# A change to a kernel

A Trainium2 kernel in raw Bass. Each change is traced through the code before it is run; then its result is given, and at the end why.

## The inputs

From the reference program:

~~~python
kernel_name = 'mk_dlrm_tower_d1_rec_r8_3f83d3'
~~~

The reference program's inputs, by name, type and shape:

~~~text
dense_ctx: float32 [1024, 16]
ids: int32 [1024, 32]
tbl_0: float32 [12500, 64]
tbl_1: float32 [125000, 64]
tbl_2: float32 [125000, 64]
tbl_3: float32 [1250, 64]
tbl_4: float32 [1250, 64]
tbl_5: float32 [125000, 64]
tbl_6: float32 [1000, 64]
tbl_7: float32 [1250, 64]
tbl_8: float32 [12500, 64]
tbl_9: float32 [12500, 64]
tbl_10: float32 [12500, 64]
tbl_11: float32 [1000, 64]
tbl_12: float32 [1250, 64]
tbl_13: float32 [1250, 64]
tbl_14: float32 [1250, 64]
tbl_15: float32 [12500, 64]
tbl_16: float32 [1000, 64]
tbl_17: float32 [1000, 64]
tbl_18: float32 [1250, 64]
tbl_19: float32 [1000, 64]
tbl_20: float32 [1000, 64]
tbl_21: float32 [1000, 64]
tbl_22: float32 [1000, 64]
tbl_23: float32 [1250, 64]
tbl_24: float32 [12500, 64]
tbl_25: float32 [1250, 64]
tbl_26: float32 [1250, 64]
tbl_27: float32 [12500, 64]
tbl_28: float32 [1250, 64]
tbl_29: float32 [1250, 64]
tbl_30: float32 [1000, 64]
tbl_31: float32 [1000, 64]
W_top1: float32 [208, 512]
b_top1: float32 [512]
W_top2: float32 [512, 256]
b_top2: float32 [256]
W_top3: float32 [256, 1]
L0_rec_W1: float32 [128, 1024]
L0_rec_b1: float32 [128]
L0_rec_W2: float32 [128, 2048]
L0_rec_b2: float32 [128]
~~~

## The kernel

This version passes the check below.

~~~python
from contextlib import ExitStack
import concourse.bass as bass
from concourse import mybir
F32 = mybir.dt.float32
BF16 = mybir.dt.bfloat16
I32 = mybir.dt.int32
U32 = mybir.dt.uint32
ALU = mybir.AluOpType
ACT = mybir.ActivationFunctionType
AX_X = mybir.AxisListType.X
P = 128
FIELDS = 32
D = 64
NB = 1024
TILES = NB // P
DD = 4
N = DD * P
PER_TILE = D // DD
CHUNKS = TILES * PER_TILE
HID = 64
CIN = 128
DENSE = 16
TOP1, TOP2 = 512, 256
PARTS = 3
YS, XS = 4, 4
BETA = (31, 30, 16, 13)
B16 = 2
RING = 10
L2G = 4
PER = 3 * L2G + YS + 1 + L2G
MT1, MT2 = TOP1 // P, TOP2 // P
HALF = 512
def first_product(c):
    return c * PER + YS + 1
def dlrm_tower(nc, dense, ids, tables, W_top1, b_top1, W_top2, b_top2, W_top3,
               W1a, W1b, b1, W2, b2, identity, select, out):
    with ExitStack() as ctx:
        def sb(name, shape, dt=F32):
            return ctx.enter_context(nc.sbuf_tensor(name, shape, dt))
        def sem(name):
            return ctx.enter_context(nc.semaphore(name))
        idx = sb("idx", [P, TILES, FIELDS], I32)
        emb = sb("emb", [P, FIELDS, TILES * D])
        ident = sb("ident", [P, P])
        sel32 = sb("sel32", [PARTS * FIELDS, YS + 1, P])
        sel = sb("sel", [PARTS * FIELDS, YS + 1, P], BF16)
        identb = sb("identb", [P, P], BF16)
        w1t = sb("w1t", [P, YS + 1, CIN])
        w2t = sb("w2t", [P, YS * XS, CIN])
        w1s = sb("w1s", [P, YS, CIN])
        bias1 = sb("bias1", [P, 1])
        bias2 = sb("bias2", [P, 1])
        parts = sb("parts", [P, DD, PARTS, FIELDS], BF16)
        rest = sb("rest", [P, DD, FIELDS])
        stack = sb("stack", [PARTS * FIELDS, 2, N], BF16)
        bsb = sb("bsb", [P, 2, N])
        work = sb("work", [P, (RING + 2 * XS) * N])
        prod = work[:, 0:RING * N].rearrange("p (r n) -> p r n", n=N)
        xr = work[:, RING * N:].rearrange("p (c a n) -> p c a n", c=2, a=XS)
        p16 = sb("p16", [P, N])
        d1 = sb("d1", [P, N])
        d2 = sb("d2", [P, N])
        z1 = sb("z1", [P, TILES * N])
        z2 = sb("z2", [P, TILES * N])
        za = sb("za", [P, NB])
        zb = sb("zb", [P, NB])
        wt1 = sb("wt1", [P, 2, TOP1])
        wt2 = sb("wt2", [P, MT1, TOP2])
        wt3 = sb("wt3", [P, MT2])
        bt1 = sb("bt1", [P, MT1])
        bt2 = sb("bt2", [P, MT2])
        ysb = sb("ysb", [1, NB])
        flat = emb[:, :, :].rearrange("p f n -> p (f n)")
        h1 = flat[:, 0:MT1 * NB].rearrange("p (m n) -> p m n", m=MT1)
        h2 = flat[:, MT1 * NB:(MT1 + MT2) * NB].rearrange("p (m n) -> p m n", m=MT2)
        ybank = ctx.enter_context(nc.psum_tensor("ybank", [P, YS + 1, N], F32))
        misc = ctx.enter_context(nc.psum_tensor("misc", [P, N], F32))
        acc2 = ctx.enter_context(nc.psum_tensor("acc2", [P, 2, N], F32))
        misc_b = misc[:, :].bitcast(BF16)
        def ytile(j, parity):
            return ybank[:, YS if j == 0 and parity else j, :]
        s_idx = sem("s_idx")
        s_const = sem("s_const")
        s_w = sem("s_w")
        s_top = sem("s_top")
        s_gath = [sem(f"s_gath{t}") for t in range(TILES)]
        s_rows = sem("s_rows")
        s_zero = sem("s_zero")
        s_cast = sem("s_cast")
        s_w1 = sem("s_w1")
        s_hi = sem("s_hi")
        s_rest = sem("s_rest")
        s_mid = sem("s_mid")
        s_parts = sem("s_parts")
        s_tp = sem("s_tp")
        s_stack = sem("s_stack")
        s_bgen = sem("s_bgen")
        s_b = sem("s_b")
        s_y = sem("s_y")
        s_prod = sem("s_prod")
        s_used = sem("s_used")
        s_x = sem("s_x")
        s_shuf = sem("s_shuf")
        s_d1 = sem("s_d1")
        s_d2 = sem("s_d2")
        s_z1 = sem("s_z1")
        s_z2 = sem("s_z2")
        s_zf = sem("s_zf")
        s_mm = sem("s_mm")
        s_act = sem("s_act")
        s_out = sem("s_out")
        block = ctx.enter_context(nc.Block())
        @block.sync
        def _(sp):
            sp.dma_start(idx[:, :, :], ids.rearrange("(t p) f -> p t f", p=P)).then_inc(s_idx, 16)
            sp.dma_start(ident[:, :], identity).then_inc(s_const, 16)
            sp.dma_start(sel32[:, :, :], select.rearrange("p (j n) -> p j n", n=P)).then_inc(s_const, 16)
            sp.dma_start(w1t[:, :, :], W1a.rearrange("p (t o) -> p t o", o=CIN)).then_inc(s_w, 16)
            sp.dma_start(w1s[:, :, :], W1b.rearrange("p (t o) -> p t o", o=CIN)).then_inc(s_w, 16)
            sp.dma_start(w2t[:, :, :], W2.rearrange("p (t o) -> p t o", o=CIN)).then_inc(s_w, 16)
            sp.dma_start(bias1[:, :], b1).then_inc(s_w, 16)
            sp.dma_start(bias2[:, :], b2).then_inc(s_w, 16)
            sp.wait_ge(s_zero, 3)
            z_rows = HID + CIN
            sp.dma_start(wt1[HID:P, 0, :], W_top1[0:HID, :]).then_inc(s_top, 16)
            sp.dma_start(wt1[:, 1, :], W_top1[HID:z_rows, :]).then_inc(s_top, 16)
            sp.dma_start(wt1[0:DENSE, 0, :], W_top1[z_rows:z_rows + DENSE, :]).then_inc(s_top, 16)
            sp.dma_start(wt2[:, :, :], W_top2.rearrange("(k p) n -> p k n", p=P)).then_inc(s_top, 16)
            sp.dma_start(wt3[:, :], W_top3).then_inc(s_top, 16)
            sp.dma_start(bt1[:, :], b_top1).then_inc(s_top, 16)
            sp.dma_start(bt2[:, :], b_top2).then_inc(s_top, 16)
            sp.dma_start(za[0:DENSE, :], dense).then_inc(s_top, 16)
            for t in range(TILES):
                sp.wait_ge(s_gath[t], 16 * FIELDS)
                sp.sem_inc(s_rows, PER_TILE)
            sp.wait_ge(s_act, 2 * (MT1 + MT2 + 1))
            sp.dma_start(out.rearrange("b o -> o b"), ysb[0:1, :]).then_inc(s_out, 16)
            sp.wait_ge(s_out, 16)
        @block.gpsimd
        def _(pool):
            pool.wait_ge(s_idx, 16)
            for t in range(TILES):
                for f in range(FIELDS):
                    nc.gpsimd.indirect_dma_start(
                        emb[:, f, t * D:(t + 1) * D], None, tables[f],
                        bass.IndirectOffsetOnAxis(idx[:, t, f:f + 1].bitcast(U32), 0)).then_inc(s_gath[t], 16)
        def transpose_parts(pe, c):
            pe.wait_ge(s_parts, c + 1)
            for dd in range(DD):
                last = nc.tensor.transpose(misc_b[0:PARTS * FIELDS, dd * P:(dd + 1) * P],
                                           parts[:, dd, :, :].rearrange("p k f -> p (k f)"), identb[:, :])
            last.then_inc(s_tp, 1)
        def make_y(j, parity):
            nc.tensor.matmul(ytile(j, parity), sel[:, j, :], stack[:, parity, :],
                             start=True, stop=True).then_inc(s_y, 1)
        def make_b(pe, c, parity):
            pe.wait_ge(s_stack, c + 1)
            nc.tensor.matmul(misc[:, :], sel[:, YS, :], stack[:, parity, :],
                             start=True, stop=True).then_inc(s_bgen, 1)
        def layer1(pe, c, before):
            pe.wait_ge(s_b, c + 1)
            for j in range(YS):
                pe.wait_ge(s_prod, before + j + 1)
                nc.tensor.matmul(misc[:, :], w1t[:, j, :], prod[:, (12 + j) % RING, :],
                                 start=(j == 0), stop=False).then_inc(s_used, 1)
            pe.wait_ge(s_prod, before + YS + 1)
            nc.tensor.matmul(misc[:, :], w1t[:, YS, :], p16[:, :], start=False, stop=True).then_inc(s_used, 1)
        def layer2_group(pe, c, parity, j, slot, before, start, stop):
            for a in range(XS):
                pe.wait_ge(s_prod, before + a + 1)
                nc.tensor.matmul(acc2[:, parity, :], w2t[:, j * XS + a, :], prod[:, (slot + a) % RING, :],
                                 start=(start and a == 0), stop=(stop and a == XS - 1)).then_inc(s_used, 1)
        @block.tensor
        def _(pe):
            pe.wait_ge(s_const, 32)
            pe.wait_ge(s_w, 16 * 5)
            pe.wait_ge(s_w1, 2)
            pe.wait_ge(s_cast, 2)
            transpose_parts(pe, 0)
            make_b(pe, 0, 0)
            for j in range(YS):
                make_y(j, 0)
            layer1(pe, 0, 0)
            pe.wait_ge(s_x, 2)
            pe.wait_ge(s_d1, 1)
            transpose_parts(pe, 1)
            def iteration(c, parity, last1=False, last2=False, start2=True):
                at = first_product(c)
                if start2:
                    pe.wait_ge(s_d2, c - 1)
                layer2_group(pe, c, parity, 1, 0, at, True, False)
                if not last1:
                    make_b(pe, c + 1, 1 - parity)
                    make_y(0, 1 - parity)
                    pe.wait_ge(s_prod, at + L2G)
                    make_y(1, 1 - parity)
                layer2_group(pe, c, parity, 2, L2G, at + L2G, False, False)
                if not last1:
                    pe.wait_ge(s_prod, at + 2 * L2G)
                    make_y(2, 1 - parity)
                layer2_group(pe, c, parity, 3, 2 * L2G, at + 2 * L2G, False, False)
                if not last1:
                    pe.wait_ge(s_prod, at + 3 * L2G)
                    make_y(3, 1 - parity)
                    layer1(pe, c + 1, at + 3 * L2G)
                skip = 0 if last1 else YS + 1
                layer2_group(pe, c, parity, 0, 3 * L2G + YS, at + 3 * L2G + skip, False, True)
                if not last2:
                    pe.wait_ge(s_x, 2 * c + 4)
                    pe.wait_ge(s_d1, c + 2)
                    transpose_parts(pe, c + 2)
            iteration(0, 0, start2=False)
            iteration(1, 1, start2=False)
            with pe.Fori(2, CHUNKS - 3, 2) as c:
                iteration(c, 0)
                iteration(c + 1, 1)
            iteration(CHUNKS - 2, 0, last2=True)
            iteration(CHUNKS - 1, 1, last1=True, last2=True)
            pe.wait_ge(s_top, 16 * 8)
            n = 0
            for half in range(NB // HALF):
                cols = slice(half * HALF, (half + 1) * HALF)
                pe.wait_ge(s_zf, 2 * (half + 1))
                for m in range(MT1):
                    if n >= YS:
                        pe.wait_ge(s_act, n - YS + 1)
                    for k, z in enumerate((za, zb)):
                        last = nc.tensor.matmul(ybank[:, n % YS, :], wt1[:, k, m * P:(m + 1) * P], z[:, cols],
                                                start=(k == 0), stop=(k == 1))
                    last.then_inc(s_mm, 1)
                    n += 1
                for m in range(MT2):
                    pe.wait_ge(s_act, n)
                    for k in range(MT1):
                        last = nc.tensor.matmul(ybank[:, n % YS, :], wt2[:, k, m * P:(m + 1) * P],
                                                h1[:, k, cols], start=(k == 0), stop=(k == MT1 - 1))
                    last.then_inc(s_mm, 1)
                    n += 1
                pe.wait_ge(s_act, n)
                for k in range(MT2):
                    last = nc.tensor.matmul(ybank[0:1, n % YS, :], wt3[:, k:k + 1], h2[:, k, cols],
                                            start=(k == 0), stop=(k == MT2 - 1))
                last.then_inc(s_mm, 1)
                n += 1
        def chunk_rows(c):
            return emb[:, :, bass.ds(c * DD, DD)].rearrange("p f d -> p d f")
        def split_high(act, c):
            act.wait_ge(s_rows, c + 1)
            act.wait_ge(s_tp, c)
            nc.scalar.copy(parts[:, :, 0, :], chunk_rows(c)).then_inc(s_hi, 1)
        def split_middle(act, c):
            act.wait_ge(s_rest, c + 1)
            nc.scalar.copy(parts[:, :, 1, :], rest[:, :, :]).then_inc(s_mid, 1)
        def copy_stack(act, c, parity):
            act.wait_ge(s_tp, c + 1)
            nc.scalar.copy(stack[:, parity, :], misc_b[0:PARTS * FIELDS, 0:N]).then_inc(s_stack, 1)
        def copy_b(act, c, parity):
            act.wait_ge(s_bgen, c + 1)
            nc.scalar.copy(bsb[:, parity, :], misc[:, :]).then_inc(s_b, 1)
        def relu1(act, c, parity, before, first=False):
            act.wait_ge(s_used, before + YS + 1)
            for half in range(2):
                nc.scalar.activation(xr[half * HID:(half + 1) * HID, parity, 0, :], misc[0:HID, :], ACT.Relu,
                                     bias=bias1[0:HID, :]).then_inc(s_x, 1)
            if not first:
                act.wait_ge(s_z1, c)
            nc.scalar.activation(d1[HID:P, :], misc[HID:P, :], ACT.Relu, bias=bias1[HID:P, :]).then_inc(s_d1, 1)
        @block.scalar
        def _(act):
            act.wait_ge(s_const, 32)
            nc.scalar.copy(identb[:, :], ident[:, :]).then_inc(s_cast, 1)
            nc.scalar.copy(sel[:, :, :], sel32[:, :, :]).then_inc(s_cast, 1)
            act.wait_ge(s_w, 16 * 5)
            act.wait_ge(s_rows, 1)
            nc.scalar.copy(parts[:, :, 0, :], emb[:, :, 0:DD].rearrange("p f d -> p d f")).then_inc(s_hi, 1)
            split_middle(act, 0)
            copy_stack(act, 0, 0)
            copy_b(act, 0, 0)
            split_high(act, 1)
            split_middle(act, 1)
            relu1(act, 0, 0, 0, first=True)
            def iteration(c, parity, last1=False, last2=False, first=False):
                at = first_product(c)
                if not last1:
                    copy_stack(act, c + 1, 1 - parity)
                if not last2:
                    split_high(act, c + 2)
                if not last1:
                    copy_b(act, c + 1, 1 - parity)
                if not last2:
                    split_middle(act, c + 2)
                if not last1:
                    relu1(act, c + 1, 1 - parity, at + 3 * L2G)
                act.wait_ge(s_used, at + (PER - YS - 1 if last1 else PER))
                if not first:
                    act.wait_ge(s_z2, c)
                nc.scalar.activation(d2[:, :], acc2[:, parity, :], ACT.Relu, bias=bias2[:, :]).then_inc(s_d2, 1)
            iteration(0, 0, first=True)
            iteration(1, 1)
            with act.Fori(2, CHUNKS - 3, 2) as c:
                iteration(c, 0)
                iteration(c + 1, 1)
            iteration(CHUNKS - 2, 0, last2=True)
            iteration(CHUNKS - 1, 1, last1=True, last2=True)
            act.wait_ge(s_top, 16 * 8)
            n = 0
            for half in range(NB // HALF):
                cols = slice(half * HALF, (half + 1) * HALF)
                for m in range(MT1):
                    act.wait_ge(s_mm, n + 1)
                    nc.scalar.activation(h1[:, m, cols], ybank[:, n % YS, :], ACT.Relu,
                                         bias=bt1[:, m:m + 1]).then_inc(s_act, 1)
                    n += 1
                for m in range(MT2):
                    act.wait_ge(s_mm, n + 1)
                    nc.scalar.activation(h2[:, m, cols], ybank[:, n % YS, :], ACT.Relu,
                                         bias=bt2[:, m:m + 1]).then_inc(s_act, 1)
                    n += 1
                act.wait_ge(s_mm, n + 1)
                nc.scalar.copy(ysb[0:1, cols], ybank[0:1, n % YS, :]).then_inc(s_act, 1)
                n += 1
        def split_rest(dve, c):
            dve.wait_ge(s_hi, c + 1)
            nc.vector.tensor_tensor(rest[:, :, :], chunk_rows(c), parts[:, :, 0, :], ALU.subtract)\
              .then_inc(s_rest, 1)
        def split_low(dve, c):
            dve.wait_ge(s_mid, c + 1)
            nc.vector.tensor_tensor(parts[:, :, 2, :], rest[:, :, :], parts[:, :, 1, :], ALU.subtract)\
              .then_inc(s_parts, 1)
        def products1(dve, c, parity, before, first=False):
            dve.wait_ge(s_b, c + 1)
            for j in range(YS):
                dve.wait_ge(s_y, YS * c + j + 1)
                if not first:
                    dve.wait_ge(s_used, before + j + 1 - RING)
                nc.vector.tensor_tensor(prod[:, (12 + j) % RING, :], ytile(j, parity), bsb[:, parity, :],
                                        ALU.mult).then_inc(s_prod, 1)
            rows = slice(B16 * FIELDS, (B16 + 1) * FIELDS)
            if not first:
                dve.wait_ge(s_used, before + YS + 1 - PER)
            nc.vector.tensor_tensor(p16[0:FIELDS, :], ytile(0, parity)[0:FIELDS, :], bsb[rows, parity, :],
                                    ALU.mult).then_inc(s_prod, 1)
        def products2(dve, c, parity, j, slot, before, back, shuffles=False):
            for a in range(XS):
                if shuffles and a:
                    nc.vector.stream_shuffle(xr[:, parity, a, :], xr[:, parity, 0, :],
                                             [(i + a) % FIELDS for i in range(FIELDS)]).then_inc(s_shuf, 1)
                    dve.wait_ge(s_shuf, c * (XS - 1) + a)
                if back:
                    dve.wait_ge(s_used, before + a + 1 - back)
                nc.vector.tensor_tensor(prod[:, (slot + a) % RING, :], ytile(j, parity), xr[:, parity, a, :],
                                        ALU.mult).then_inc(s_prod, 1)
        def add_z(dve, c, z, d, lo, ready, done):
            dve.wait_ge(ready, c + 1)
            if not isinstance(c, int) or c > 0:
                dve.wait_ge(done, c)
            here = z[lo:P, bass.ds(c // PER_TILE * N, N)]
            nc.vector.tensor_tensor(here, here, d[lo:P, :], ALU.add).then_inc(done, 1)
        @block.vector
        def _(dve):
            nc.vector.memset(p16[:, :], 0.0).then_inc(s_zero, 1)
            nc.vector.memset(za[:, :], 0.0).then_inc(s_zero, 1)
            nc.vector.memset(wt1[:, 0, :], 0.0).then_inc(s_zero, 1)
            nc.vector.memset(z1[:, :], 0.0).then_inc(s_zero, 1)
            nc.vector.memset(z2[:, :], 0.0).then_inc(s_zero, 1)
            dve.wait_ge(s_w, 16 * 5)
            nc.vector.tensor_tensor(w1t[:, 1:YS, :], w1t[:, 1:YS, :], w1s[:, 1:YS, :], ALU.add).then_inc(s_w1, 1)
            nc.vector.tensor_tensor(w1t[:, 0, :], w1t[:, 0, :], w1s[:, 0, :], ALU.add).then_inc(s_w1, 1)
            split_rest(dve, 0)
            split_low(dve, 0)
            dve.wait_ge(s_zero, 5)
            products1(dve, 0, 0, 0, first=True)
            split_rest(dve, 1)
            split_low(dve, 1)
            def iteration(c, parity, last1=False, last2=False, first=False):
                at = first_product(c)
                dve.wait_ge(s_x, 2 * c + 2)
                dve.wait_ge(s_y, YS * c + YS)
                products2(dve, c, parity, 1, 0, at, 0 if first else RING + 1, shuffles=True)
                if not last2:
                    split_rest(dve, c + 2)
                products2(dve, c, parity, 2, L2G, at + L2G, 0 if first else RING)
                if not last2:
                    split_low(dve, c + 2)
                products2(dve, c, parity, 3, 2 * L2G, at + 2 * L2G, RING)
                add_z(dve, c, z1, d1, HID, s_d1, s_z1)
                if not first:
                    add_z(dve, c - 1, z2, d2, 0, s_d2, s_z2)
                if not last1:
                    products1(dve, c + 1, 1 - parity, at + 3 * L2G)
                skip = 0 if last1 else YS + 1
                products2(dve, c, parity, 0, 3 * L2G + YS, at + 3 * L2G + skip, RING + 1 - (YS + 1 - skip))
            iteration(0, 0, first=True)
            iteration(1, 1)
            with dve.Fori(2, CHUNKS - 3, 2) as c:
                iteration(c, 0)
                iteration(c + 1, 1)
            iteration(CHUNKS - 2, 0, last2=True)
            iteration(CHUNKS - 1, 1, last1=True, last2=True)
            add_z(dve, CHUNKS - 1, z2, d2, 0, s_d2, s_z2)
            dve.wait_ge(s_z1, CHUNKS)
            dve.wait_ge(s_z2, CHUNKS)
            for half in range(NB // HALF):
                cols = slice(half * HALF, (half + 1) * HALF)
                wide = slice(half * HALF * DD, (half + 1) * HALF * DD)
                for z, zs, lo in ((z1, za, HID), (z2, zb, 0)):
                    nc.vector.tensor_reduce(zs[lo:P, cols].rearrange("p (t b) -> p t b", b=P),
                                            z[lo:P, wide].rearrange("p (t d b) -> p t b d", d=DD, b=P),
                                            AX_X, ALU.add).then_inc(s_zf, 1)
def kernel(**inputs):
    import numpy as np
    import concourse.bacc as bacc
    from concourse.bass_utils import run_bass_kernel_spmd
    select = np.zeros((PARTS * FIELDS, YS + 1, 4, FIELDS), np.float32)
    for j in range(YS + 1):
        for q in range(4):
            turn = BETA[q] if j == YS else 4 * j + 16 * (q // 2)
            for i in range(FIELDS):
                select[(i + turn) % FIELDS::FIELDS, j, q, i] = 1.0
    def pair_rows(q, i, j, a):
        y = (i + 4 * j + 16 * (q // 2)) % FIELDS
        return (32 * (q % 2) + (i + a) % FIELDS, y)
    q, i = (v.reshape(-1) for v in np.meshgrid(np.arange(4), np.arange(FIELDS), indexing="ij"))
    w1 = np.asarray(inputs["L0_rec_W1"]).reshape(CIN, FIELDS, FIELDS)
    w2 = np.asarray(inputs["L0_rec_W2"]).reshape(CIN, HID, FIELDS)
    w1a = np.zeros((P, YS + 1, CIN), w1.dtype)
    w1b = np.zeros((P, YS, CIN), w1.dtype)
    for j in range(YS):
        y, b = (i + 4 * j + 16 * (q // 2)) % FIELDS, (i + np.array(BETA)[q]) % FIELDS
        w1a[:, j], w1b[:, j] = w1[:, y, b].T, w1[:, b, y].T
    w1b[B16 * FIELDS:(B16 + 1) * FIELDS, 0] = 0
    first = np.arange(FIELDS)
    w1a[0:FIELDS, YS] = w1[:, first, (first + 16) % FIELDS].T
    w2p = np.stack([w2[(slice(None), *pair_rows(q, i, j, a))].T for j in range(YS) for a in range(XS)], axis=1)
    arrays = {f"tbl_{f}": np.ascontiguousarray(inputs[f"tbl_{f}"]) for f in range(FIELDS)}
    for name in ("ids", "W_top1", "W_top2"):
        arrays[name] = np.ascontiguousarray(inputs[name])
    arrays["dense"] = np.ascontiguousarray(np.asarray(inputs["dense_ctx"]).T)
    for name, parts in (("b_top1", MT1), ("b_top2", MT2), ("W_top3", MT2), ("L0_rec_b1", 1), ("L0_rec_b2", 1)):
        arrays[name] = np.ascontiguousarray(np.asarray(inputs[name]).reshape(parts, P).T)
    arrays["W1a"], arrays["W1b"], arrays["W2"] = w1a.reshape(P, -1), w1b.reshape(P, -1), w2p.reshape(P, -1)
    arrays["identity"] = np.eye(P, dtype=np.float32)
    arrays["select"] = select.reshape(PARTS * FIELDS, (YS + 1) * P)
    nc = bacc.Bacc("TRN2", target_bir_lowering=False, num_devices=1)
    aps = {name: nc.dram_tensor(f"in_{name}", a.shape, mybir.dt.from_np(a.dtype), kind="ExternalInput").ap()
           for name, a in arrays.items()}
    out = nc.dram_tensor("out", (NB, 1), F32, kind="ExternalOutput").ap()
    dlrm_tower(nc, aps["dense"], aps["ids"], [aps[f"tbl_{f}"] for f in range(FIELDS)],
               aps["W_top1"], aps["b_top1"], aps["W_top2"], aps["b_top2"], aps["W_top3"],
               aps["W1a"], aps["W1b"], aps["L0_rec_b1"], aps["W2"], aps["L0_rec_b2"],
               aps["identity"], aps["select"], out)
    r = run_bass_kernel_spmd(nc, [{f"in_{name}": a for name, a in arrays.items()}], core_ids=[0])
    return r.results[0]["out"]
~~~

## The check

Each version is built for the chip and then run in the instruction-level simulator with its race detector on. The run must end, and the outputs must be finite and agree with the reference within bounds. A version can fail by a data race, a semaphore race, a deadlock, NaN or inf, wrong values, a read of memory that it has not written, or a refusal by the build. The simulator fills memory that was never written with NaN and refuses most reads of bytes that still belong to an earlier tile.

## Change 1, to the kernel above

~~~diff
--- before.py
+++ after.py
@@ -2,6 +2,7 @@
 import concourse.bass as bass
 from concourse import mybir
 F32 = mybir.dt.float32
+F32R = mybir.dt.float32r
 BF16 = mybir.dt.bfloat16
 I32 = mybir.dt.int32
 U32 = mybir.dt.uint32
@@ -25,13 +26,18 @@
 YS, XS = 4, 4
 BETA = (31, 30, 16, 13)
 B16 = 2
-RING = 10
-L2G = 4
-PER = 3 * L2G + YS + 1 + L2G
+SPLIT = XS - 1
+WHOLE_RING = 8
+RAW_RING = 6
+PART_RING = 6
+WHOLE = (YS - 1) + YS + 1
+L1_AT, E_AT = YS - 1, 2 * YS - 1
+PAIRS = YS * SPLIT
+EMB_TILES = 2
 MT1, MT2 = TOP1 // P, TOP2 // P
 HALF = 512
-def first_product(c):
-    return c * PER + YS + 1
+def whole_before(c):
+    return c * WHOLE + YS
 def dlrm_tower(nc, dense, ids, tables, W_top1, b_top1, W_top2, b_top2, W_top3,
                W1a, W1b, b1, W2, b2, identity, select, out):
     with ExitStack() as ctx:
@@ -40,7 +46,9 @@
         def sem(name):
             return ctx.enter_context(nc.semaphore(name))
         idx = sb("idx", [P, TILES, FIELDS], I32)
-        emb = sb("emb", [P, FIELDS, TILES * D])
+        idxs = sb("idxs", [P, FIELDS], I32)
+        land = sb("land", [P, FIELDS, D])
+        emb = sb("emb", [P, FIELDS, EMB_TILES * D])
         ident = sb("ident", [P, P])
         sel32 = sb("sel32", [PARTS * FIELDS, YS + 1, P])
         sel = sb("sel", [PARTS * FIELDS, YS + 1, P], BF16)
@@ -54,9 +62,13 @@
         rest = sb("rest", [P, DD, FIELDS])
         stack = sb("stack", [PARTS * FIELDS, 2, N], BF16)
         bsb = sb("bsb", [P, 2, N])
-        work = sb("work", [P, (RING + 2 * XS) * N])
-        prod = work[:, 0:RING * N].rearrange("p (r n) -> p r n", n=N)
-        xr = work[:, RING * N:].rearrange("p (c a n) -> p c a n", c=2, a=XS)
+        w2h = sb("w2h", [P, PAIRS, CIN], F32R)
+        w2l = sb("w2l", [P, PAIRS, CIN], F32R)
+        whole = sb("whole", [P, WHOLE_RING, N])
+        raw = sb("raw", [P, RAW_RING, N])
+        high = sb("high", [P, PART_RING, N], F32R)
+        low = sb("low", [P, PART_RING, N], F32R)
+        xr = sb("xr", [P, 2, XS, N])
         p16 = sb("p16", [P, N])
         d1 = sb("d1", [P, N])
         d2 = sb("d2", [P, N])
@@ -70,9 +82,8 @@
         bt1 = sb("bt1", [P, MT1])
         bt2 = sb("bt2", [P, MT2])
         ysb = sb("ysb", [1, NB])
-        flat = emb[:, :, :].rearrange("p f n -> p (f n)")
-        h1 = flat[:, 0:MT1 * NB].rearrange("p (m n) -> p m n", m=MT1)
-        h2 = flat[:, MT1 * NB:(MT1 + MT2) * NB].rearrange("p (m n) -> p m n", m=MT2)
+        h1 = sb("h1", [P, MT1, HALF])
+        h2 = sb("h2", [P, MT2, HALF])
         ybank = ctx.enter_context(nc.psum_tensor("ybank", [P, YS + 1, N], F32))
         misc = ctx.enter_context(nc.psum_tensor("misc", [P, N], F32))
         acc2 = ctx.enter_context(nc.psum_tensor("acc2", [P, 2, N], F32))
@@ -83,11 +94,13 @@
         s_const = sem("s_const")
         s_w = sem("s_w")
         s_top = sem("s_top")
-        s_gath = [sem(f"s_gath{t}") for t in range(TILES)]
+        s_gath = sem("s_gath")
         s_rows = sem("s_rows")
+        s_idxs = sem("s_idxs")
         s_zero = sem("s_zero")
         s_cast = sem("s_cast")
         s_w1 = sem("s_w1")
+        s_w2 = sem("s_w2")
         s_hi = sem("s_hi")
         s_rest = sem("s_rest")
         s_mid = sem("s_mid")
@@ -97,8 +110,14 @@
         s_bgen = sem("s_bgen")
         s_b = sem("s_b")
         s_y = sem("s_y")
-        s_prod = sem("s_prod")
-        s_used = sem("s_used")
+        s_whole = sem("s_whole")
+        s_p16 = sem("s_p16")
+        s_raw = sem("s_raw")
+        s_high = sem("s_high")
+        s_low = sem("s_low")
+        s_wused = sem("s_wused")
+        s_sum1 = sem("s_sum1")
+        s_pused = sem("s_pused")
         s_x = sem("s_x")
         s_shuf = sem("s_shuf")
         s_d1 = sem("s_d1")
@@ -130,20 +149,58 @@
             sp.dma_start(bt1[:, :], b_top1).then_inc(s_top, 16)
             sp.dma_start(bt2[:, :], b_top2).then_inc(s_top, 16)
             sp.dma_start(za[0:DENSE, :], dense).then_inc(s_top, 16)
-            for t in range(TILES):
-                sp.wait_ge(s_gath[t], 16 * FIELDS)
-                sp.sem_inc(s_rows, PER_TILE)
+            for t in range(EMB_TILES):
+                sp.wait_ge(s_gath, 16 * FIELDS * (t + 1))
+                sp.dma_start(emb[:, :, t * D:(t + 1) * D], land[:, :, :]).then_inc(s_rows, 16)
+            with sp.Fori(EMB_TILES, TILES) as t:
+                sp.wait_ge(s_gath, t * (16 * FIELDS) + 16 * FIELDS)
+                sp.wait_ge(s_parts, t * PER_TILE - PER_TILE)
+                sp.dma_start(emb[:, :, bass.ds(t % EMB_TILES * D, D)], land[:, :, :]).then_inc(s_rows, 16)
             sp.wait_ge(s_act, 2 * (MT1 + MT2 + 1))
             sp.dma_start(out.rearrange("b o -> o b"), ysb[0:1, :]).then_inc(s_out, 16)
             sp.wait_ge(s_out, 16)
         @block.gpsimd
         def _(pool):
+            def gather(f):
+                nc.gpsimd.indirect_dma_start(
+                    land[:, f, :], None, tables[f],
+                    bass.IndirectOffsetOnAxis(idxs[:, f:f + 1].bitcast(U32), 0)).then_inc(s_gath, 16)
+            def next_rows(t):
+                nc.gpsimd.tensor_copy(idxs[:, :], idx[:, t, :] if isinstance(t, int) else
+                                      idx[:, bass.ds(t, 1), :].rearrange("p t f -> p (t f)")).then_inc(s_idxs, 1)
+            def low_parts(c, k):
+                for i in range(k, k + SPLIT):
+                    pool.wait_ge(s_high, c * PAIRS + i + 1)
+                    if not (isinstance(c, int) and c == 0 and i < PART_RING):
+                        pool.wait_ge(s_pused, c * PAIRS + (i + 1 - PART_RING))
+                    nc.gpsimd.tensor_tensor(low[:, i % PART_RING, :], raw[:, i % RAW_RING, :],
+                                            high[:, i % PART_RING, :].bitcast(F32), ALU.subtract)\
+                      .then_inc(s_low, 1)
+            def iteration(c, fields):
+                for g in range(YS):
+                    if g == YS - 1:
+                        for f in fields:
+                            gather(f)
+                    low_parts(c, g * SPLIT)
             pool.wait_ge(s_idx, 16)
-            for t in range(TILES):
-                for f in range(FIELDS):
-                    nc.gpsimd.indirect_dma_start(
-                        emb[:, f, t * D:(t + 1) * D], None, tables[f],
-                        bass.IndirectOffsetOnAxis(idx[:, t, f:f + 1].bitcast(U32), 0)).then_inc(s_gath[t], 16)
+            next_rows(0)
+            pool.wait_ge(s_idxs, 1)
+            for f in range(FIELDS):
+                gather(f)
+            each = FIELDS // PER_TILE
+            pool.wait_ge(s_rows, 16)
+            next_rows(1)
+            pool.wait_ge(s_idxs, 2)
+            for g in range(PER_TILE):
+                iteration(g, range(g * each, (g + 1) * each))
+            with pool.Fori(1, TILES - 1) as t:
+                pool.wait_ge(s_rows, t * 16 + 16)
+                next_rows(t + 1)
+                pool.wait_ge(s_idxs, t + 2)
+                for g in range(PER_TILE):
+                    iteration(t * PER_TILE + g, range(g * each, (g + 1) * each))
+            with pool.Fori(CHUNKS - PER_TILE, CHUNKS) as c:
+                iteration(c, ())
         def transpose_parts(pe, c):
             pe.wait_ge(s_parts, c + 1)
             for dd in range(DD):
@@ -157,54 +214,61 @@
             pe.wait_ge(s_stack, c + 1)
             nc.tensor.matmul(misc[:, :], sel[:, YS, :], stack[:, parity, :],
                              start=True, stop=True).then_inc(s_bgen, 1)
-        def layer1(pe, c, before):
+        def use_whole(pe, before, k, psum, weights, start, stop=False):
+            pe.wait_ge(s_whole, before + k + 1)
+            nc.tensor.matmul(psum, weights, whole[:, (k - L1_AT) % WHOLE_RING, :], start=start, stop=stop)\
+              .then_inc(s_wused, 1)
+        def layer1(pe, c, before, k):
             pe.wait_ge(s_b, c + 1)
             for j in range(YS):
-                pe.wait_ge(s_prod, before + j + 1)
-                nc.tensor.matmul(misc[:, :], w1t[:, j, :], prod[:, (12 + j) % RING, :],
-                                 start=(j == 0), stop=False).then_inc(s_used, 1)
-            pe.wait_ge(s_prod, before + YS + 1)
-            nc.tensor.matmul(misc[:, :], w1t[:, YS, :], p16[:, :], start=False, stop=True).then_inc(s_used, 1)
-        def layer2_group(pe, c, parity, j, slot, before, start, stop):
-            for a in range(XS):
-                pe.wait_ge(s_prod, before + a + 1)
-                nc.tensor.matmul(acc2[:, parity, :], w2t[:, j * XS + a, :], prod[:, (slot + a) % RING, :],
-                                 start=(start and a == 0), stop=(stop and a == XS - 1)).then_inc(s_used, 1)
+                use_whole(pe, before, k + j, misc[:, :], w1t[:, j, :], start=(j == 0))
+            pe.wait_ge(s_p16, c + 1)
+            nc.tensor.matmul(misc[:, :], w1t[:, YS, :], p16[:, :], start=False, stop=True).then_inc(s_sum1, 1)
+        def use_split(pe, c, k, j, a, psum, last=False):
+            slot, tile = k % PART_RING, j * SPLIT + a - 1
+            pe.wait_ge(s_high, c * PAIRS + k + 1)
+            nc.tensor.matmul(psum, w2h[:, tile, :], high[:, slot, :], start=False, stop=False)
+            nc.tensor.matmul(psum, w2l[:, tile, :], high[:, slot, :], start=False, stop=False)
+            pe.wait_ge(s_low, c * PAIRS + k + 1)
+            nc.tensor.matmul(psum, w2h[:, tile, :], low[:, slot, :], start=False, stop=last)\
+              .then_inc(s_pused, 1)
         @block.tensor
         def _(pe):
             pe.wait_ge(s_const, 32)
             pe.wait_ge(s_w, 16 * 5)
             pe.wait_ge(s_w1, 2)
+            pe.wait_ge(s_w2, 2)
             pe.wait_ge(s_cast, 2)
             transpose_parts(pe, 0)
             make_b(pe, 0, 0)
             for j in range(YS):
                 make_y(j, 0)
-            layer1(pe, 0, 0)
+            layer1(pe, 0, -L1_AT, L1_AT)
             pe.wait_ge(s_x, 2)
             pe.wait_ge(s_d1, 1)
             transpose_parts(pe, 1)
             def iteration(c, parity, last1=False, last2=False, start2=True):
-                at = first_product(c)
+                at = whole_before(c)
+                sum2 = acc2[:, parity, :]
                 if start2:
                     pe.wait_ge(s_d2, c - 1)
-                layer2_group(pe, c, parity, 1, 0, at, True, False)
+                for j in range(1, YS):
+                    use_whole(pe, at, j - 1, sum2, w2t[:, j * XS, :], start=(j == 1))
                 if not last1:
                     make_b(pe, c + 1, 1 - parity)
                     make_y(0, 1 - parity)
-                    pe.wait_ge(s_prod, at + L2G)
-                    make_y(1, 1 - parity)
-                layer2_group(pe, c, parity, 2, L2G, at + L2G, False, False)
+                for j in range(1, YS):
+                    for a in range(1, XS):
+                        if not last1 and a == XS - 1:
+                            pe.wait_ge(s_raw, c * PAIRS + j * SPLIT)
+                            make_y(j, 1 - parity)
+                        use_split(pe, c, (j - 1) * SPLIT + a - 1, j, a, sum2)
+                skip = 0 if last1 else YS
                 if not last1:
-                    pe.wait_ge(s_prod, at + 2 * L2G)
-                    make_y(2, 1 - parity)
-                layer2_group(pe, c, parity, 3, 2 * L2G, at + 2 * L2G, False, False)
-                if not last1:
-                    pe.wait_ge(s_prod, at + 3 * L2G)
-                    make_y(3, 1 - parity)
-                    layer1(pe, c + 1, at + 3 * L2G)
-                skip = 0 if last1 else YS + 1
-                layer2_group(pe, c, parity, 0, 3 * L2G + YS, at + 3 * L2G + skip, False, True)
+                    layer1(pe, c + 1, at, L1_AT)
+                use_whole(pe, at, L1_AT + skip, sum2, w2t[:, 0, :], start=False)
+                for a in range(1, XS):
+                    use_split(pe, c, (YS - 1) * SPLIT + a - 1, 0, a, sum2, last=(a == XS - 1))
                 if not last2:
                     pe.wait_ge(s_x, 2 * c + 4)
                     pe.wait_ge(s_d1, c + 2)
@@ -233,19 +297,19 @@
                     pe.wait_ge(s_act, n)
                     for k in range(MT1):
                         last = nc.tensor.matmul(ybank[:, n % YS, :], wt2[:, k, m * P:(m + 1) * P],
-                                                h1[:, k, cols], start=(k == 0), stop=(k == MT1 - 1))
+                                                h1[:, k, :], start=(k == 0), stop=(k == MT1 - 1))
                     last.then_inc(s_mm, 1)
                     n += 1
                 pe.wait_ge(s_act, n)
                 for k in range(MT2):
-                    last = nc.tensor.matmul(ybank[0:1, n % YS, :], wt3[:, k:k + 1], h2[:, k, cols],
+                    last = nc.tensor.matmul(ybank[0:1, n % YS, :], wt3[:, k:k + 1], h2[:, k, :],
                                             start=(k == 0), stop=(k == MT2 - 1))
                 last.then_inc(s_mm, 1)
                 n += 1
         def chunk_rows(c):
-            return emb[:, :, bass.ds(c * DD, DD)].rearrange("p f d -> p d f")
+            return emb[:, :, bass.ds(c % (EMB_TILES * PER_TILE) * DD, DD)].rearrange("p f d -> p d f")
         def split_high(act, c):
-            act.wait_ge(s_rows, c + 1)
+            act.wait_ge(s_rows, c // PER_TILE * 16 + 16)
             act.wait_ge(s_tp, c)
             nc.scalar.copy(parts[:, :, 0, :], chunk_rows(c)).then_inc(s_hi, 1)
         def split_middle(act, c):
@@ -257,8 +321,14 @@
         def copy_b(act, c, parity):
             act.wait_ge(s_bgen, c + 1)
             nc.scalar.copy(bsb[:, parity, :], misc[:, :]).then_inc(s_b, 1)
-        def relu1(act, c, parity, before, first=False):
-            act.wait_ge(s_used, before + YS + 1)
+        def high_parts(act, c, k):
+            for i in range(k, k + SPLIT):
+                act.wait_ge(s_raw, c * PAIRS + i + 1)
+                if not (isinstance(c, int) and c == 0 and i < PART_RING):
+                    act.wait_ge(s_pused, c * PAIRS + (i + 1 - PART_RING))
+                nc.scalar.copy(high[:, i % PART_RING, :], raw[:, i % RAW_RING, :]).then_inc(s_high, 1)
+        def relu1(act, c, parity, first=False):
+            act.wait_ge(s_sum1, c + 1)
             for half in range(2):
                 nc.scalar.activation(xr[half * HID:(half + 1) * HID, parity, 0, :], misc[0:HID, :], ACT.Relu,
                                      bias=bias1[0:HID, :]).then_inc(s_x, 1)
@@ -271,27 +341,30 @@
             nc.scalar.copy(identb[:, :], ident[:, :]).then_inc(s_cast, 1)
             nc.scalar.copy(sel[:, :, :], sel32[:, :, :]).then_inc(s_cast, 1)
             act.wait_ge(s_w, 16 * 5)
-            act.wait_ge(s_rows, 1)
+            act.wait_ge(s_rows, 16)
             nc.scalar.copy(parts[:, :, 0, :], emb[:, :, 0:DD].rearrange("p f d -> p d f")).then_inc(s_hi, 1)
             split_middle(act, 0)
             copy_stack(act, 0, 0)
             copy_b(act, 0, 0)
             split_high(act, 1)
             split_middle(act, 1)
-            relu1(act, 0, 0, 0, first=True)
+            relu1(act, 0, 0, first=True)
             def iteration(c, parity, last1=False, last2=False, first=False):
-                at = first_product(c)
                 if not last1:
                     copy_stack(act, c + 1, 1 - parity)
+                high_parts(act, c, 0)
                 if not last2:
                     split_high(act, c + 2)
                 if not last1:
                     copy_b(act, c + 1, 1 - parity)
+                high_parts(act, c, SPLIT)
                 if not last2:
                     split_middle(act, c + 2)
+                high_parts(act, c, 2 * SPLIT)
+                high_parts(act, c, 3 * SPLIT)
                 if not last1:
-                    relu1(act, c + 1, 1 - parity, at + 3 * L2G)
-                act.wait_ge(s_used, at + (PER - YS - 1 if last1 else PER))
+                    relu1(act, c + 1, 1 - parity)
+                act.wait_ge(s_pused, c * PAIRS + PAIRS)
                 if not first:
                     act.wait_ge(s_z2, c)
                 nc.scalar.activation(d2[:, :], acc2[:, parity, :], ACT.Relu, bias=bias2[:, :]).then_inc(s_d2, 1)
@@ -308,12 +381,12 @@
                 cols = slice(half * HALF, (half + 1) * HALF)
                 for m in range(MT1):
                     act.wait_ge(s_mm, n + 1)
-                    nc.scalar.activation(h1[:, m, cols], ybank[:, n % YS, :], ACT.Relu,
+                    nc.scalar.activation(h1[:, m, :], ybank[:, n % YS, :], ACT.Relu,
                                          bias=bt1[:, m:m + 1]).then_inc(s_act, 1)
                     n += 1
                 for m in range(MT2):
                     act.wait_ge(s_mm, n + 1)
-                    nc.scalar.activation(h2[:, m, cols], ybank[:, n % YS, :], ACT.Relu,
+                    nc.scalar.activation(h2[:, m, :], ybank[:, n % YS, :], ACT.Relu,
                                          bias=bt2[:, m:m + 1]).then_inc(s_act, 1)
                     n += 1
                 act.wait_ge(s_mm, n + 1)
@@ -327,29 +400,25 @@
             dve.wait_ge(s_mid, c + 1)
             nc.vector.tensor_tensor(parts[:, :, 2, :], rest[:, :, :], parts[:, :, 1, :], ALU.subtract)\
               .then_inc(s_parts, 1)
-        def products1(dve, c, parity, before, first=False):
+        def make_whole(dve, before, k, y, x, wait=True):
+            if wait:
+                dve.wait_ge(s_wused, before + k + 1 - WHOLE_RING)
+            nc.vector.tensor_tensor(whole[:, (k - L1_AT) % WHOLE_RING, :], y, x, ALU.mult).then_inc(s_whole, 1)
+        def products1(dve, c, parity, before, k, first=False):
             dve.wait_ge(s_b, c + 1)
             for j in range(YS):
                 dve.wait_ge(s_y, YS * c + j + 1)
-                if not first:
-                    dve.wait_ge(s_used, before + j + 1 - RING)
-                nc.vector.tensor_tensor(prod[:, (12 + j) % RING, :], ytile(j, parity), bsb[:, parity, :],
-                                        ALU.mult).then_inc(s_prod, 1)
+                make_whole(dve, before, k + j, ytile(j, parity), bsb[:, parity, :],
+                           wait=not isinstance(c, int) or c > 1)
             rows = slice(B16 * FIELDS, (B16 + 1) * FIELDS)
             if not first:
-                dve.wait_ge(s_used, before + YS + 1 - PER)
+                dve.wait_ge(s_sum1, c)
             nc.vector.tensor_tensor(p16[0:FIELDS, :], ytile(0, parity)[0:FIELDS, :], bsb[rows, parity, :],
-                                    ALU.mult).then_inc(s_prod, 1)
-        def products2(dve, c, parity, j, slot, before, back, shuffles=False):
-            for a in range(XS):
-                if shuffles and a:
-                    nc.vector.stream_shuffle(xr[:, parity, a, :], xr[:, parity, 0, :],
-                                             [(i + a) % FIELDS for i in range(FIELDS)]).then_inc(s_shuf, 1)
-                    dve.wait_ge(s_shuf, c * (XS - 1) + a)
-                if back:
-                    dve.wait_ge(s_used, before + a + 1 - back)
-                nc.vector.tensor_tensor(prod[:, (slot + a) % RING, :], ytile(j, parity), xr[:, parity, a, :],
-                                        ALU.mult).then_inc(s_prod, 1)
+                                    ALU.mult).then_inc(s_p16, 1)
+        def make_split(dve, c, k, y, x):
+            if not (isinstance(c, int) and c == 0 and k < RAW_RING):
+                dve.wait_ge(s_low, c * PAIRS + (k + 1 - RAW_RING))
+            nc.vector.tensor_tensor(raw[:, k % RAW_RING, :], y, x, ALU.mult).then_inc(s_raw, 1)
         def add_z(dve, c, z, d, lo, ready, done):
             dve.wait_ge(ready, c + 1)
             if not isinstance(c, int) or c > 0:
@@ -366,30 +435,44 @@
             dve.wait_ge(s_w, 16 * 5)
             nc.vector.tensor_tensor(w1t[:, 1:YS, :], w1t[:, 1:YS, :], w1s[:, 1:YS, :], ALU.add).then_inc(s_w1, 1)
             nc.vector.tensor_tensor(w1t[:, 0, :], w1t[:, 0, :], w1s[:, 0, :], ALU.add).then_inc(s_w1, 1)
+            def tiles(w, a0):
+                return w[:, :, :].rearrange("p (j a) o -> p j (a o)", j=YS)[:, :, a0 * CIN:]
+            nc.vector.tensor_copy(tiles(w2h, 0), tiles(w2t, 1)).then_inc(s_w2, 1)
+            dve.wait_ge(s_w2, 1)
+            nc.vector.tensor_tensor(tiles(w2l, 0), tiles(w2t, 1), tiles(w2h, 0).bitcast(F32), ALU.subtract)\
+              .then_inc(s_w2, 1)
             split_rest(dve, 0)
             split_low(dve, 0)
             dve.wait_ge(s_zero, 5)
-            products1(dve, 0, 0, 0, first=True)
+            products1(dve, 0, 0, -L1_AT, L1_AT, first=True)
             split_rest(dve, 1)
             split_low(dve, 1)
             def iteration(c, parity, last1=False, last2=False, first=False):
-                at = first_product(c)
+                at = whole_before(c)
                 dve.wait_ge(s_x, 2 * c + 2)
                 dve.wait_ge(s_y, YS * c + YS)
-                products2(dve, c, parity, 1, 0, at, 0 if first else RING + 1, shuffles=True)
-                if not last2:
-                    split_rest(dve, c + 2)
-                products2(dve, c, parity, 2, L2G, at + L2G, 0 if first else RING)
-                if not last2:
-                    split_low(dve, c + 2)
-                products2(dve, c, parity, 3, 2 * L2G, at + 2 * L2G, RING)
+                for j in range(1, YS):
+                    make_whole(dve, at, j - 1, ytile(j, parity), xr[:, parity, 0, :], wait=not first)
+                for j in range(1, YS):
+                    for a in range(1, XS):
+                        if j == 1:
+                            nc.vector.stream_shuffle(xr[:, parity, a, :], xr[:, parity, 0, :],
+                                                     [(i + a) % FIELDS for i in range(FIELDS)]).then_inc(s_shuf, 1)
+                            dve.wait_ge(s_shuf, c * SPLIT + a)
+                        make_split(dve, c, (j - 1) * SPLIT + a - 1, ytile(j, parity), xr[:, parity, a, :])
+                    if j == 1 and not last2:
+                        split_rest(dve, c + 2)
+                    if j == 2 and not last2:
+                        split_low(dve, c + 2)
                 add_z(dve, c, z1, d1, HID, s_d1, s_z1)
                 if not first:
                     add_z(dve, c - 1, z2, d2, 0, s_d2, s_z2)
                 if not last1:
-                    products1(dve, c + 1, 1 - parity, at + 3 * L2G)
-                skip = 0 if last1 else YS + 1
-                products2(dve, c, parity, 0, 3 * L2G + YS, at + 3 * L2G + skip, RING + 1 - (YS + 1 - skip))
+                    products1(dve, c + 1, 1 - parity, at, L1_AT)
+                skip = 0 if last1 else YS
+                make_whole(dve, at, L1_AT + skip, ytile(0, parity), xr[:, parity, 0, :])
+                for a in range(1, XS):
+                    make_split(dve, c, (YS - 1) * SPLIT + a - 1, ytile(0, parity), xr[:, parity, a, :])
             iteration(0, 0, first=True)
             iteration(1, 1)
             with dve.Fori(2, CHUNKS - 3, 2) as c:
~~~

### Trace

1. Hunks in order.
- Constants: `RING`, `L2G`, `PER` become `WHOLE_RING=8`, `RAW_RING=6`, `PART_RING=6`, `WHOLE=8`, `PAIRS=12`, `EMB_TILES=2`; `F32R` is added.
- Buffers: `emb` shrinks to two tiles; `land`, `idxs`, `w2h`, `w2l`, `whole`, `raw`, `high`, `low`, `h1`, `h2` are new. PSUM is unchanged.
- Semaphores: one `s_gath`, plus `s_idxs`, `s_w2`, `s_whole`, `s_p16`, `s_raw`, `s_high`, `s_low`, `s_wused`, `s_sum1`, `s_pused`.
- SP: copies `land` into an `emb` slot, raising `s_rows` by 16.
- Pool: gathers into `land`, two fields per chunk, mixed with `low_parts`.
- PE: `use_whole` and `use_split`.
- ACT: `high_parts`; `split_high` waits on the new `s_rows` scale; `h1`/`h2` hold one half.
- DVE: `make_whole`, `make_split`, and the `w2h`/`w2l` split.

2. Space, bytes per partition.
- `idx` through `emb`: 1024+128+8192+16384 = 25728.
- `ident` through `w1s`: 512+2560+1280+256+2560+8192+2048 = 17408, so 43136.
- Biases, `parts`, `rest`, `stack`, `bsb`: 8+768+512+2048+4096 = 7432, so 50568.
- `w2h`, `w2l`: 12288. `whole`: 16384. `raw`, `high`, `low`: 36864. `xr`: 16384. Running 132488.
- `p16`, `d1`, `d2`: 6144. `z1`, `z2`: 32768. `za`, `zb`: 8192. Running 179592.
- `wt1`, `wt2`: 8192. Small weights: 32. `ysb`: 4096. `h1`, `h2`: 12288. Total 204200.
- The Trainium skill gives about 208 KiB usable. It fits with about 8,600 bytes over, ahead of padding on a few small tensors.

3. Do the new operands suit their engines? `low_parts` on Pool reads and writes SBUF only. `use_split` puts F32R on both sides of each matmul, and `high` and `w2h` are written by ACT and DVE under their F32R names. F32R and F32 matmuls share an `acc2` group; the Trainium skill does not say that this is refused. PSUM is 5+1+2 = 8 banks. PE waits `s_w2` to 2 before using `w2h` and `w2l`. No refusal is visible.

4. `whole` slots. Chunk 0's layer-1 products are indices 0..3 in slots 0..3. Iteration 0 writes indices 4..6 in slots 5..7, then chunk 1's layer-1 products at indices 7..10 in slots 0..3 with no `s_wused` wait. Is that a race with `layer1(0)`? DVE passed `dve.wait_ge(s_x, 2 * c + 2)`, and `s_x` follows `s_sum1`, raised by the last matmul of `layer1(0)`. The skill states that MATMULs complete in program order. Index 11 in slot 4 waits for 4. Iteration 1, k=0, reuses slot 5 (index 4) and waits for 12+1-8 = 5. This is right.

5. Split rings. `raw` slot k%6 is reused after `s_low` reaches 12c+k-5, covering the sixth-previous pair; `s_low` follows `s_high`, so both readers are finished. `high` and `low` wait for `s_pused` at the same distance, and `s_pused` sits on the third matmul of the pair. These close.

6. `land` and `emb` reuse. Tile 1's gathers come after `pool.wait_ge(s_rows, 16)`, so the first copy has read `land`, and the 32 DMAs that share `s_gath` are all down before later ones start. `emb` slot reuse at t=2 waits for `s_parts` 2*16-16 = 16, the end of chunk 15. No overwrite.

7. When is tile 1 complete? `PER_TILE = D // DD` = 16, so `each = FIELDS // PER_TILE` = 2. Chunk g gathers fields 2g and 2g+1, and does so inside `if g == YS - 1:`, after three `low_parts` calls of that chunk. Fields 28, 29 are issued in chunk 14 and fields 30, 31 in chunk 15. SP's copy of tile 1 needs `sp.wait_ge(s_gath, 16 * FIELDS * (t + 1))` = 1024, hence all 32.

8. When does ACT need tile 1? `split_high(act, c + 2)` runs two chunks ahead. In iteration c=14 it is `split_high(act, 16)`, whose wait is `c // PER_TILE * 16 + 16` = 32, the second copy. Its position is:
   - `copy_stack(act, 15, ...)`
   - `high_parts(act, 14, 0)`, giving pairs 0..2
   - `split_high(act, 16)`
   - `copy_b`, then `high_parts(act, 14, SPLIT)`.

9. Can Pool reach the last gathers meanwhile? ACT is one in-order instruction stream, so while stopped at `s_rows >= 32` the count of `s_high` is 14*12+3 = 171. Pool in chunk 14 does `low_parts(14, 0)` with waits 169..171 and passes, then `low_parts(14, 3)` waits `pool.wait_ge(s_high, c * PAIRS + i + 1)` = 168+3+1 = 172. Nothing but `high_parts(14, 3)` can supply 172, and that lies behind ACT's stop. Fields 28..31 are therefore never issued: `s_gath` holds at 512+28*16 = 960, below 1024.

10. Is there another supplier of tile 1? `gather` is called only for tile 0 up front and then by `iteration`; `s_rows` is raised only by SP's copies. The first `s_rows` count is 16. No other increment breaks the cycle ACT → SP → Pool → ACT.

11. Earlier chunks: for c=0..13, `split_high(c+2)` reaches chunk 15 at most and needs `s_rows` 16, already met. `make_y(j)` waits `s_raw` to 12c+3j, and PE has already taken the whole product of that j through `s_whole`. `make_b` follows the prior `s_x` and `s_d1` waits. Chunks 0 to 13 run without a visible fault.

12. Weighing: the cycle at chunk 14 is certain on every schedule, since it depends on program order and counts alone. Races were looked for in the rings, `land` and the PSUM banks and not found; a build refusal over F32R is the remaining alternative. The forecast is a deadlock: ACT on `s_rows` 32, SP on `s_gath` 1024, Pool on `s_high` 172.

Verdict before the run: it deadlocks (chance of passing: 3 in 100).

### Result

The version deadlocked.

~~~text
DeadlockException: Deadlock detected!
simulate(): machine quiescent with 11 timeline(s) still parked — deadlock:
  Core 0: ACT waits for SP, SP waits for PL, PL waits for ACT.
  The program has branches, so an instruction said to be still to come may never run.
  Core 0: ACT is stuck at I-3152 (EventSemaphore, just before kernel.py:314): s_rows (Sem105) is 16 and must be >= 32. SP I-72 (DMACopy, kernel.py:154) would add 16, but SP is stuck at it; 1 more instruction would add to it.
  Core 0: SP is stuck at I-72 (DMACopy, kernel.py:154): s_gath (Sem104) is 960 and must be >= 1024. PL I-817 (DMACopy, kernel.py:165) would add 16, but comes 13 instructions after I-798, where PL is stuck; 35 more instructions would add to it.
  Core 0: PL is stuck at I-798 (EventSemaphore, just before kernel.py:176): s_high (Sem123) is 171 and must be >= 172. ACT I-3130 (TensorCopy, kernel.py:329) adds 1 on each pass of its loop, and ACT is stuck in that loop at I-3152; 47 more instructions would add to it.
  Core 0: DVE is stuck at I-4090 (FusedRegOps, just before kernel.py:397): s_hi (Sem111) is 16 and must be >= 17. ACT I-3153 (TensorCopy, kernel.py:314) adds 1 on each pass of its loop, and ACT is stuck in that loop at I-3152; 1 more instruction would add to it.
  Core 0: PE is stuck at I-2534 (Matmult, kernel.py:230): s_high (Sem123) i
~~~

## Trying a fix

Step 9 of the trace found this: ACT's `s_rows` 16 of 32, SP's `s_gath` 960 of 1024 and PL's `s_high` 171 of 172 are its cycle. The repair must issue all 32 gathers by local chunk 13; `each` sets that for every tile.

~~~diff
--- before.py
+++ after.py
@@ -188,10 +188,10 @@
             for f in range(FIELDS):
                 gather(f)
-            each = FIELDS // PER_TILE
+            each = -(-FIELDS // (PER_TILE - 2))
             pool.wait_ge(s_rows, 16)
             next_rows(1)
             pool.wait_ge(s_idxs, 2)
             for g in range(PER_TILE):
-                iteration(g, range(g * each, (g + 1) * each))
+                iteration(g, range(FIELDS)[g * each:(g + 1) * each])
             with pool.Fori(1, TILES - 1) as t:
                 pool.wait_ge(s_rows, t * 16 + 16)
@@ -199,5 +199,5 @@
                 pool.wait_ge(s_idxs, t + 2)
                 for g in range(PER_TILE):
-                    iteration(t * PER_TILE + g, range(g * each, (g + 1) * each))
+                    iteration(t * PER_TILE + g, range(FIELDS)[g * each:(g + 1) * each])
             with pool.Fori(CHUNKS - PER_TILE, CHUNKS) as c:
                 iteration(c, ())
~~~

`each` becomes 3, so fields 30 and 31 go out in local chunk 10, ahead of ACT's stop in chunk 14; the slice clamps at 32 and leaves later chunks empty. Still 32 gathers per tile, after the same `s_rows` wait, so `land` and `idxs` stay guarded. No space is added. Slot reuse from tile 2, the top layers and the F32R values have not run yet; a fault hidden there is the main risk. Chance of passing: 82 in 100.

The patched version passed the check.

The run confirms that the cycle is gone; the build took the version, no race was reported, and the outputs are within bounds (not run on a chip). The patch cures the fault; it gives up the even spread, as local chunks 11 to 15 issue no gathers. "must issue all 32 gathers by local chunk 13" holds only for gathers that follow their chunk's `low_parts(c, SPLIT)`, as those at `g == YS - 1` do; ahead of that call they could still go out in local chunk 14. "for every tile" is false: tile 0 is gathered up front. That the F32R values "have not run yet" is false too: `s_high` at 171 counts copies into the F32R tiles `high` that had run; what had not happened was the comparison of the outputs.

## Why change 1 failed

The rule comes from the code: each queue stops at its own wait, so a batch must be issued in full from a place that needs nothing behind the consumer's wait for that batch. Before the change Pool waited only for `s_idx` and then issued all the gathers, with no dependence on ACT. The cycle is in the semaphore counts, so a chip would hang too (not run).

The trace in hindsight. The forecast was right, by the right cause; steps 7 to 9 decided it. The byte total of 204200 recounts exactly, and the build accepted the space. Step 3's doubt over F32R beside F32 matmuls in one `acc2` group is settled for the build and the simulator, since the patched version keeps it and passes. The pass also bears out, on that run, the slot reuse that steps 4 to 6 argued. Step 11 agrees with the message: the stall comes at chunk 14's counts.

To carry over. When a producer's work is interleaved with chunk-by-chunk work that itself depends on the consumer, find the point at which the consumer, including its prefetch distance, first waits for the whole batch, and check that nothing the producer must wait for before its last item lies behind that point.
